# A change to a kernel

A Trainium2 kernel in raw Bass. Each change is traced through the code before it is run; then its result is given, and at the end why.

## The inputs

From the reference program:

~~~python
kernel_name = 'mk_sandwich_d2_jaxref_r8_b8f403'
~~~

The reference program's inputs, by name, type and shape:

~~~text
L0_attn_x: float32 [4, 1024, 128]
L0_attn_W_in: float32 [512, 128]
L0_attn_conv_w: float32 [256, 1, 3]
L0_attn_conv_b: float32 [256]
L0_attn_W_xproj: float32 [40, 256]
L0_attn_W_dt: float32 [256, 8]
L0_attn_b_dt: float32 [256]
L0_attn_A_log: float32 [256, 16]
L0_attn_D: float32 [256]
L0_attn_W_out: float32 [128, 256]
L0_ffn_gate_w: float32 [8, 128]
L0_ffn_W1: float32 [8, 128, 512]
L0_ffn_b1: float32 [8, 512]
L0_ffn_W2: float32 [8, 512, 128]
L0_ffn_b2: float32 [8, 128]
L0_ffn_sW1: float32 [128, 512]
L0_ffn_sb1: float32 [512]
L0_ffn_sW2: float32 [512, 128]
L0_ffn_sb2: float32 [128]
L1_attn_Wq: float32 [128, 512]
L1_attn_Wkv: float32 [128, 1024]
L1_attn_Wout: float32 [512, 128]
L1_attn_lambda_q1: float32 [32]
L1_attn_lambda_k1: float32 [32]
L1_attn_lambda_q2: float32 [32]
L1_attn_lambda_k2: float32 [32]
L1_attn_gamma: float32 [64]
L1_ffn_ln1_w: float32 [128]
L1_ffn_ln1_b: float32 [128]
L1_ffn_ln2_w: float32 [128]
L1_ffn_ln2_b: float32 [128]
L1_ffn_smha_sim: float32 [128, 8]
L1_ffn_smha_gates: float32 [8]
L1_ffn_q_proj: float32 [8, 128, 128]
L1_ffn_k_proj: float32 [8, 128, 128]
L1_ffn_v_proj: float32 [8, 128, 128]
L1_ffn_o_proj: float32 [8, 128, 128]
L1_ffn_moe_sim: float32 [128, 8]
L1_ffn_moe_gates: float32 [8]
L1_ffn_w1: float32 [8, 128, 128]
L1_ffn_w2: float32 [8, 128, 128]
~~~

## The kernel

This version passes the check below. Parts that the changes do not touch are left out, as marked.

~~~python
import math
from contextlib import ExitStack
import numpy as np
import concourse.bass as bass
from concourse import mybir
F32 = mybir.dt.float32
F16 = mybir.dt.float16
BF16 = mybir.dt.bfloat16
U32 = mybir.dt.uint32
ALU = mybir.AluOpType
ACT = mybir.ActivationFunctionType
AX = mybir.AxisListType.X
NB, T, C = 4, 1024, 128
NT = T // 128
LAMBDA_INIT = 0.8 - 0.6 * math.exp(-0.3)
PARAMS = {
    "x": (NB * T, C), "winT": (128, 512), "convw": (128, 2, 3), "convb": (128, 2),
    "wx": (128, 2, 104), "wdt": (8, 256), "bdt": (128, 2), "alog": (128, 2, 16), "dcol": (128, 2),
    "woT": (128, 2, 128),
    "gwT": (128, 8), "w1": (128, 9, 512), "b1": (128, 9, 4), "w2": (128, 9, 4, 128), "b2": (9, 128),
    "wqk": (128, 1024), "wv": (128, 512), "wout": (128, 4, 128), "lam": (4, 32), "gam": (128, 1),
    "lnp": (4, 128), "sims": (128, 2, 8), "gates": (2, 8),
# ... lines 23 to 25 left out
class Step:
    def __init__(self, queue, emit, after, sem=None):
        self.queue, self.emit, self.after, self.sem = queue, emit, after, sem
        self.awaited, self.count = False, 0
class Slot:
    def __init__(self, ap):
        self.ap, self.free = ap, []
class Ring:
    def __init__(self, aps):
        self.slots, self.n = [Slot(a) for a in aps], 0
    def take(self):
        s = self.slots[self.n % len(self.slots)]
        self.n += 1
        return s
def flat(xs):
    out = []
    for x in xs:
        if isinstance(x, (list, tuple)):
            out += flat(x)
        elif x is not None:
            out.append(x)
    return out
def program(nc, d, out, phases="MFAD"):
    ctx = ExitStack()
    with ctx:
        def sb(name, shape, dt=F32):
            return ctx.enter_context(nc.sbuf_tensor(name, shape, dt))[tuple(slice(None) for _ in shape)]
        def sem(name):
            return ctx.enter_context(nc.semaphore(name))
        ps = [ctx.enter_context(nc.psum_tensor(f"ps{i}", [128, 1024], F32)) for i in range(4)]
        bank = [Slot(ps[i // 2][:, 512 * (i % 2):512 * (i % 2) + 512]) for i in range(8)]
        queues = {q: [] for q in ("pe", "act", "dve", "pool", "sp")}
        own = {q: sem("s_" + q) for q in queues}
        def add(q, emit, *after, sem=None):
            s = Step(q, emit, flat(after), sem)
            for a in s.after:
                a.awaited = True
            queues[q].append(s)
            return s
        def mm(o, l, r, st, sp, *after):
            return add("pe", lambda e: e.matmul(o, l, r, start=st, stop=sp), *after)
        def tr(o, i, idn, *after):
            return add("pe", lambda e: e.transpose(o, i, idn), *after)
        def act(o, i, f, *after, bias=0.0, scale=1.0, acc=None):
            if f == ACT.Copy:
                return add("act", lambda e: e.activation(o, i, f, scale=scale), *after)
            return add("act", lambda e: e.activation(o, i, f, bias=bias, scale=scale, accum_out=acc), *after)
        def tt(o, a, b, op, *after, q="dve"):
            return add(q, lambda e: e.tensor_tensor(o, a, b, op), *after)
        def ts(o, a, s1, s2, op0, op1, *after, q="dve"):
            if op1 is None:
                return add(q, lambda e: e.tensor_scalar(o, a, s1, None, op0), *after)
            return add(q, lambda e: e.tensor_scalar(o, a, s1, s2, op0, op1), *after)
        def stt(o, a, s, b, op0, op1, *after):
            return add("dve", lambda e: e.scalar_tensor_tensor(out=o, in0=a, scalar=s, in1=b, op0=op0, op1=op1),
                       *after)
        def cp(o, a, *after, q="dve"):
            return add(q, lambda e: e.tensor_copy(o, a), *after)
        def red(o, a, op, *after, negate=False):
            return add("dve", lambda e: e.tensor_reduce(o, a, AX, op, negate=negate), *after)
        def recip(o, a, *after):
            return add("dve", lambda e: e.reciprocal(o, a), *after)
        def dma(o, i, s, *after, q="sp"):
            return add(q, lambda e: e.dma_start(o, i), *after, sem=s)
        def fill(o, v, *after, q="dve"):
            return add(q, lambda e: e.memset(o, v), *after)
        X = sb("X", [128, 32, 128])
# ... lines 93 to 95 left out
        SEL = sb("sel", [128, 4096], BF16)
# ... lines 97 to 107 left out
        BIG = sb("BIG", [128, 9216])
        WB = sb("WB", [128, 9216])
# ... lines 110 to 112 left out
        def load(dst, name, view=None):
            consts.append(dma(dst, d[name] if view is None else view, s_c))
# ... lines 115 to 130 left out
        K = consts[-1]
# ... lines 132 to 156 left out
        def transposes(src, deps, dstslot, banks, ev="act"):
            fr = dstslot.free
            toks = []
            n = len(src)
            for h in range((n + 3) // 4):
                bk = banks[h % len(banks)]
                m = min(4, n - 4 * h)
                t = [tr(bk.ap[:, 128 * j:128 * j + 128], src[4 * h + j], ident[:, :], deps[4 * h + j], K,
                        bk.free) for j in range(m)]
                o, i = dstslot.ap[:, 512 * h:512 * h + 128 * m], bk.ap[:, 0:128 * m]
                if ev == "act":
                    c = act(o, i, ACT.Copy, t[-1], fr)
                else:
                    c = cp(o, i, t[-1], fr)
                bk.free = [c]
                toks.append(c)
            return toks, t[-1]
        def split(hi, lo, src, scale, deps, free):
            t1 = act(hi, src, ACT.Copy, deps, free, scale=scale)
            return t1, stt(lo, src, scale, hi, ALU.mult, ALU.subtract, t1)
        def transposes_split(src, deps, dst, free, banks):
            toks = []
            n = len(src)
            for h in range((n + 3) // 4):
                bk = banks[h % len(banks)]
                m = min(4, n - 4 * h)
                t = [tr(bk.ap[:, 128 * j:128 * j + 128], src[4 * h + j], ident[:, :], deps[4 * h + j], K,
                        bk.free) for j in range(m)]
                c = slice(512 * h, 512 * h + 128 * m)
                t1, t2 = split(dst[:, 0, c], dst[:, 1, c], bk.ap[:, 0:128 * m], XS, t[-1], free)
                bk.free = [t2]
                toks.append([t1, t2])
            return toks, t[-1]
        def product(o, w, x, st, sp, *after):
            mm(o, w[0], x[0], st, False, *after)
            mm(o, w[0], x[1], False, False, *after)
            return mm(o, w[1], x[0], False, sp, *after)
        XS, WS = 16.0, 256.0
        BACK = 1.0 / (XS * WS)
        def tiles_of(b):
            return [X[:, 8 * b + j, :] for j in range(8)]
        def residual(src, deps, b, src_slots, q="dve"):
            s = ln_buf.take()
            o = yield from layernorm(src, deps, [s.ap[:, j, :] for j in range(8)], s.free)
            for sl in src_slots:
                sl.free = [o[-1]]
            r = tt(X[:, 8 * b:8 * b + 8, :], X[:, 8 * b:8 * b + 8, :], s.ap[:, :, :], ALU.add, o[-1], xtok[b], q=q)
            s.free = [r]
            xtok[b] = [r]
            return r
        MA = sb("MA", [128, 5 * 2048 + 2052])
# ... lines 208 to 210 left out
        BC = sb("bc", [128, 3072], BF16)
# ... lines 212 to 215 left out
        A_OK = ts(aneg[:, :], aneg[:, :], -1.0, None, ALU.mult, None, a1)
        S_OK = []
# ... lines 218 to 222 left out
        def mamba(b):
            B = bank[0:4]
# ... lines 225 to 321 left out
            def row(n, k):
                for h in range(2):
                    m = mm(ps[k][:, 512 * h:512 * h + 512], sel[:, 16 * k + n, :], bc[:, 0, 512 * h:512 * h + 512],
                           True, True, bcok, S_OK, B[2 * k].free, B[2 * k + 1].free)
                return m
            def decay(n):
                da = [big.take() for _ in range(2)]
                return da, [act(da[c].ap, dl[:, c, :], ACT.Exp, dd[c], da[c].free, A_OK,
                                scale=aneg[:, 16 * c + n:16 * c + n + 1]) for c in range(2)]
# ... lines 331 to 336 left out
                def scan(c):
                    o, a0 = db[c].ap, da[c].ap
                    return add("dve", lambda e: e.tensor_tensor_scan(o, a0, o, 0.0, ALU.mult, ALU.add),
                               ta[c], tb[c])
# ... lines 341 to 387 left out
        HR = sb("HR", [128, 4096])
        OS = sb("OS", [128, 256])
# ... lines 390 to 408 left out
        UC = 1.1
        DC = 1.1
        def moe(b):
            MB, YB = bank[4:6], bank[6:8]
# ... lines 413 to 423 left out
            for j in range(8):
                c = slice(128 * j, 128 * j + 128)
                m = product(bk.ap[:, 8 * j:8 * j + 8], (xp[:, 0, c], xp[:, 1, c]), (gw[:, 0, :], gw[:, 1, :]), True,
                            True, xt, WF, bk.free)
            gs = gbuf.take()
            g = gs.ap
            G = lambda i: g[:, :, 8 * i:8 * i + 8]
            lg = ts(G(0), bk.ap[:, 0:64].rearrange("p (j e) -> p j e", e=8), BACK, None, ALU.mult, None, m, gs.free)
            bk.free = [lg]
            yield 2
# ... lines 434 to 445 left out
            for h in range(2):
                bk = YB[h]
                for j in range(4):
                    m = tr(bk.ap[0:9, 128 * j:128 * j + 128], comb[:, 4 * h + j, :], ident[:, :], c3, c4, bk.free)
                ct = act(combT[:, 512 * h:512 * h + 512], bk.ap[0:9, :], ACT.Copy, m, cfree)
                bk.free = [ct]
            yield 2
# ... lines 453 to 455 left out
            def down(k):
                h, e = plan[k]
                hs, bk = hid.pop(k), YB[k % 2]
                for j in range(4):
                    o = bk.ap[:, 128 * j:128 * j + 128]
                    if e == 8:
                        mm(o, combT[:, 512 * h + 128 * j:512 * h + 128 * j + 128], b2[:, :], True, False, ct,
                           bk.free)
                    for f in range(4):
                        m = mm(o, hs[f][0].ap[:, 128 * j:128 * j + 128], w2[:, e, f, :], f == 0 and e != 8, f == 3,
                               hs[f][1], bk.free)
                    if j < 3:
# ... lines 468 to 471 left out
            def combine(k):
                h, e = plan[k]
                bk, m = YB[k % 2], got[k]
                if e == 8:
                    t = act(ac.ap[:, 4 * h:4 * h + 4, :], bk.ap.rearrange("p (j c) -> p j c", c=128), ACT.Copy,
                            m, ac.free)
                    for j in range(4):
                        accs[4 * h + j] = t
                else:
                    for j in range(4):
                        J = 4 * h + j
# ... lines 483 to 485 left out
            hid, got = {}, {}
            for k, (h, e) in enumerate(plan + [(None, None)] * 2):
                if k < 18:
                    hid[k] = []
                    for f in range(4):
                        bk = MB[f % 2]
                        c, x = slice(128 * f, 128 * f + 128), slice(512 * h, 512 * h + 512)
                        m = product(bk.ap, (w1[:, 0, e, c], w1[:, 1, e, c]), (xp[:, 0, x], xp[:, 1, x]), True, True,
                                    xt[h], bk.free, WF, W_F)
                        hb = hr.take()
                        t = act(hb.ap, bk.ap, ACT.Gelu, m, hb.free, bias=small["b1"][:, e, f:f + 1], scale=BACK)
                        bk.free = [t]
                        hid[k].append((hb, t))
# ... lines 499 to 510 left out
        WA = {}
        wqk = WB[:, 0:1024]
        wv = WB[:, 1024:1536]
        wout = WB[:, 1536:2048].rearrange("p (c n) -> p c n", c=4)
        lsc = sb("lsc", [128, 8])
        def attention_setup():
            j1 = tt(BIG[:, 0:32], lam[:, 0, :], lam[:, 1, :], ALU.mult, K, [s.free for s in big.slots])
            j2 = tt(BIG[:, 32:64], lam[:, 2, :], lam[:, 3, :], ALU.mult)
            r1 = red(lsc[:, 0:1], BIG[:, 0:32], ALU.add, j1)
            r2 = red(lsc[:, 1:2], BIG[:, 32:64], ALU.add, j2)
            x = act(lsc[:, 2:4], lsc[:, 0:2], ACT.Exp, r1, r2)
            y = tt(lsc[:, 4:5], lsc[:, 3:4], lsc[:, 2:3], ALU.subtract, x)
            z = ts(lsc[:, 5:6], lsc[:, 4:5], -LAMBDA_INIT, None, ALU.add, None, y)
            w = ts(wout, wout, small["gam"][:, 0:1], 1.0 - LAMBDA_INIT, ALU.mult, ALU.mult, WA["w"])
            WA["lam"], WA["wout"] = z, w
            WA["free"] = [r1, r2]
        def score_operands(b, g):
            xs, xt = WA["x", b]
            st = WA["stack"].take()
            st.ready = []
            for w in range(2):
                hl = WA["hl"].take()
                hi, lo = hl.ap[:, 0, :], hl.ap[:, 1, :]
                tl = []
                sc = 32 ** -0.5 if w == 0 else 1.0
                for h in range(2):
                    bk = WA["ob"].take()
                    m = mm(bk.ap, wqk[:, 512 * w + 128 * g:512 * w + 128 * g + 128],
                           xs.ap[:, 512 * h:512 * h + 512], True, True, xt[h], bk.free, WA["w"])
                    t1 = act(hi[:, 512 * h:512 * h + 512], bk.ap, ACT.Copy, m, hl.free, scale=sc)
                    yield
                    t2 = stt(lo[:, 512 * h:512 * h + 512], bk.ap, sc, hi[:, 512 * h:512 * h + 512], ALU.mult,
                             ALU.subtract, t1)
                    bk.free = [t2]
# ... lines 545 to 547 left out
                for hh in range(4):
                    for r in range(3):
                        part = lo if r == 2 - w else hi
                        dm = dma(st.ap[32 * r:32 * r + 32, w, hh, :], part[32 * hh:32 * hh + 32, :],
                                 WA["dsem"][st.k][w], tl, st.free)
                hl.free = [dm]
                st.ready.append(dm)
                yield
            V = WA["V"].take()
            V.ready = []
            for h in range(2):
                bk = WA["ob"].take()
                for j in range(4):
                    m = mm(bk.ap[:, 128 * j:128 * j + 128], xs.ap[:, 512 * h + 128 * j:512 * h + 128 * j + 128],
                           wv[:, 128 * g:128 * g + 128], True, True, xt, bk.free)
                t = act(V.ap[:, 4 * h:4 * h + 4, :], bk.ap.rearrange("p (j n) -> p j n", j=4), ACT.Copy, m, V.free)
                bk.free = [t]
                V.ready.append(t)
# ... lines 566 to 568 left out
            if g == 3:
                xs.free = [m]
            WA["ops", b, g] = (st, V)
        def attention_norm(b):
            s = ln_buf.take()
            src = tiles_of(b)
            sr = st_ring.take()
            st, fr = sr.ap, sr.free
            a = []
            for j in range(8):
                a.append(add("dve", (lambda j: lambda e: e.bn_stats(st[:, j, 0:6], src[j]))(j), xtok[b], fr))
            yield
            g = [add("dve", (lambda j: lambda e: e.bn_aggr(st[:, j, 6:8], st[:, j, 0:6]))(j), a[j])
                 for j in range(8)]
            e1 = ts(st[:, :, 8:9], st[:, :, 7:8], 1e-5, None, ALU.add, None, g[-1], q="pool")
            e2 = tt(st[:, :, 9:10], st[:, :, 8:9], half[:, 0, 0:8].rearrange("p (n o) -> p n o", o=1),
                    ALU.pow, e1, H0, q="pool")
            yield
            o = [ts(s.ap[:, j, :], src[j], st[:, j, 6:7], st[:, j, 9:10], ALU.subtract, ALU.mult, e2, s.free)
                 for j in range(8)]
            sr.free = [o[-1]]
            WA["n", b] = (s, o)
            yield
        def attention_turn(b):
            s, o = WA["n", b]
            xs = xT_ring.take()
            xt = []
            for h in range(2):
                bk = WA["ob"].take()
                t = [tr(bk.ap[:, 128 * j:128 * j + 128], s.ap[:, 4 * h + j, :], ident[:, :], o[4 * h + j], K,
                        bk.free) for j in range(4)]
                xt.append(act(xs.ap[:, 512 * h:512 * h + 512], bk.ap, ACT.Copy, t[-1], xs.free))
                bk.free = [xt[-1]]
                yield
                if h == 0:
                    yield
            s.free = [t[-1]]
            WA["x", b] = (xs, xt)
        def preparation():
            def at(u, g):
                yield u
                for _ in g:
                    yield 0
# ... lines 612 to 614 left out
            for b in range(NB):
                for g in range(1, 4):
                    yield from at(64 * b + 16 * (g - 1), score_operands(b, g))
                    if g > 1 and b + 1 < NB:
                        yield from at(0, attention_norm(b + 1) if g == 2 else attention_turn(b + 1))
                if b + 1 < NB:
                    yield from at(64 * b + 48, score_operands(b + 1, 0))
        def attention_tail(b, O, ot):
# ... lines 623 to 625 left out
            def a0(i):
                sq = WA["sq"].take()
                q[i] = [sq, tt(sq.ap, o[:, i, :], o[:, i, :], ALU.mult, ot[i], sq.free, q="pool")]
            def a1(i):
                rb = WA["rb"].take()
                sq, t = q[i]
                t = red(rb.ap[:, 0, :], sq.ap.rearrange("p (h d) -> p h d", d=64), ALU.add, t, rb.free)
                sq.free = [t]
                t = ts(rb.ap[:, 1, :], rb.ap[:, 0, :], 1.0 / 64, None, ALU.mult, None, t, q="pool")
                t = tt(rb.ap[:, 2, :], rb.ap[:, 1, :], half[:, 1, 0:8], ALU.pow, t, H1, q="pool")
                t = ts(rb.ap[:, 3, :], rb.ap[:, 2, :], 1e-8, None, ALU.add, None, t, q="pool")
                q[i] = [rb, t]
            def a2(i):
                rb, t = q[i]
                t = recip(rb.ap[:, 4, :], rb.ap[:, 3, :], t)
                t = tt(o[:, i, :].rearrange("p (h d) -> p h d", d=64), o[:, i, :].rearrange("p (h d) -> p h d", d=64),
                       rb.ap[:, 4, :].rearrange("p (h o) -> p h o", o=1).to_broadcast([128, 8, 64]), ALU.mult, t)
                rb.free = [t]
                q[i] = t
            def a3(i):
                os = WA["oT"].take()
                bk = WA["ob"].take()
                for c in range(4):
                    x = tr(bk.ap[:, 128 * c:128 * c + 128], o[:, i, 128 * c:128 * c + 128], ident[:, :], q[i], bk.free)
                tk = act(os.ap, bk.ap, ACT.Copy, x, os.free)
                bk.free = [tk]
                q[i] = [os, tk, x]
            def a4(i):
                os, tk, x = q[i]
                bk = WA["ob"].take()
                for c in range(4):
                    m = mm(bk.ap[:, 0:128], os.ap[:, 128 * c:128 * c + 128], wout[:, c, :], c == 0, c == 3, tk,
                           WA["wout"], bk.free)
                os.free = [m]
                deps.append(act(y.ap[:, i, :], bk.ap[:, 0:128], ACT.Copy, m, y.free))
                bk.free = [deps[-1]]
                q[i] = x
            for k in range(8 + 4):
# ... lines 664 to 672 left out
                if 0 <= k - 3 < 8:
                    yield 0, True
                    a3(k - 3)
                if 0 <= k - 4 < 8:
                    yield 0, True
                    a4(k - 4)
            O.free = [q[7]]
# ... lines 680 to 682 left out
        def attention():
            units = [(b, g, i, pp) for b in range(NB) for g in range(4) for i in range(8) for pp in range(2)]
            per = 64
            O, ots, extra, rec = {}, {}, [], {}
            def scores(n, s_):
                b, g, i, pp = units[n]
                r = rec[n]
                st, L = r["st"], r["L"].ap
                hh = 2 * pp + s_
                Sp = ps[s_]
                b0, b1 = bank[2 * s_], bank[2 * s_ + 1]
                for h in range(2):
                    m = mm(Sp[:, 512 * h:512 * h + 512], st.ap[0:96, 0, hh, 128 * i:128 * i + 128],
                           st.ap[0:96, 1, hh, 512 * h:512 * h + 512], True, True, st.ready, b0.free, b1.free)
                mx = red(L[:, 2 * s_ + pp:2 * s_ + pp + 1], Sp[:, :], ALU.max, m, r["L"].free, negate=True)
                pb = WA["P"].take()
                t = act(pb.ap, Sp[:, :], ACT.Exp, mx, pb.free, bias=L[:, 2 * s_ + pp:2 * s_ + pp + 1],
                        acc=L[:, 4 + 2 * s_ + pp:5 + 2 * s_ + pp])
                b0.free = b1.free = [t]
                st.free = [m]
                r["P"].append(pb)
                r["e"].append(t)
            def sums(n):
                r, q = rec[n], rec[n - 1]
                L = r["L"].ap
                r["r"] = q["r"] = recip(L[:, 8:12], L[:, 4:8], r["e"], q["e"])
                c = tt(L[:, 12:14], L[:, 4:6], L[:, 10:12], ALU.mult, r["r"], q="pool")
                r["c"] = q["c"] = ts(L[:, 14:16], L[:, 12:14], lsc[:, 5:6], None, ALU.mult, None, c, WA["lam"],
                                     q="pool")
            def difference(n):
                r = rec[n]
                L, P, pp = r["L"].ap, r["P"], n % 2
                a, z, c = P[0].ap, P[1].ap, L[:, 14 + pp:15 + pp]
                x = ts(z[:, W:1024], z[:, W:1024], c, None, ALU.mult, None, r["c"], q="pool")
                x = tt(a[:, W:1024], a[:, W:1024], z[:, W:1024], ALU.add, x, q="pool")
                y = stt(a[:, 0:W], z[:, 0:W], c, a[:, 0:W], ALU.mult, ALU.add, r["c"])
                P[1].free = [x, y]
                r["D"] = [y] * (W // 128) + [x] * (8 - W // 128)
            def turn(n):
                r = rec[n]
                D = r["P"][0].ap
                dt_ = r["DT"] = WA["DT"].take()
                for k in range(8):
                    x = tr(ps[2][:, 128 * k:128 * k + 128], D[:, 128 * k:128 * k + 128], ident[:, :], r["D"][k],
                           bank[4].free, bank[5].free)
                e = act(dt_.ap, ps[2][:, :], ACT.Copy, x, dt_.free)
                bank[4].free = bank[5].free = [e]
                r["tk"] = e
                r["P"][0].free = [x]
            def weigh(n):
                b, g, i, pp = units[n]
                r = rec[n]
                V = r["V"]
                ob = bank[6]
                for k in range(8):
                    y = mm(ob.ap[64 * pp:64 * pp + 64, 0:128], V.ap[:, k, 64 * pp:64 * pp + 64],
                           r["DT"].ap[:, 128 * k:128 * k + 128], k == 0, k == 7, r["tk"], V.ready, ob.free)
                r["DT"].free = [y]
                r["y"] = y
                V.free = [y]
            def gather(n):
                os = WA["os"].take()
                e = act(os.ap, bank[6].ap[:, 0:128], ACT.Copy, rec[n]["y"], rec[n - 1]["y"], os.free)
                bank[6].free = [e]
                rec[n]["os"] = (os, e)
# ... lines 748 to 769 left out
            N = len(units)
            W, TL = 768, 4
# ... lines 772 to 774 left out
            def advance(n):
                nonlocal want
                if want is None or want > n:
                    return False
                want = next(prep, None)
                return True
            def tail(odd):
                if not extra:
                    return
                b, g, (i, ob) = extra[0]
                if settled[b] <= i and i or (ob and not odd):
                    return
                v = next(g, None)
                if v is None:
                    extra.pop(0)
                else:
                    extra[0][2] = v
            for n in range(N + 8):
                if 0 <= n - 6 < N and n % 2 == 1:
                    gather(n - 6)
                if n < N:
                    b, g, i, pp = units[n]
                    if i == 0 and pp == 0:
                        while ("ops", b, g) not in WA:
                            assert advance(n)
                        st, V = WA["ops", b, g]
                    rec[n] = {"st": st, "V": V, "L": WA["l"].take() if pp == 0 else rec[n - 1]["L"], "P": [], "e": []}
                    scores(n, 0)
                if 0 <= n - 1 < N and n % 2 == 0:
                    sums(n - 1)
                if 0 <= n - TL < N:
                    turn(n - TL)
                if n < N:
                    scores(n, 1)
                if 0 <= n - 7 < N and n % 2 == 0:
                    settle(n - 7)
                if 0 <= n - TL - 1 < N:
                    weigh(n - TL - 1)
                if 0 <= n - 2 < N:
                    difference(n - 2)
                advance(n)
                tail(n % 2 == 1)
                if n % 64 < 8 or n % 64 > 52:
                    tail(n % 2 == 1)
            assert want is None
            WA["ob"].slots = [bank[i] for i in (7, 0, 1, 2, 3)]
            while extra:
                tail(True)
        wqkv3 = WB[:, 0:3072].rearrange("p (a e h) -> p a e h", a=3, e=8)
        wo3 = WB[:, 3072:4096].rearrange("p (e h) -> p e h", e=8)
        w13 = WB[:, 4096:5120].rearrange("p (e h) -> p e h", e=8)
        w23 = WB[:, 5120:6144].rearrange("p (e h) -> p e h", e=8)
        simn = sb("simn", [128, 2, 8])
        sgm = sb("sgm", [128, 2, 8])
        ones = sb("ones", [128, 128])
        WD = {}
        ones_t = fill(ones[:, :], 1.0)
        def experts_setup():
            sq = tt(lsq[:, 0:16], small["sims"][:, :, :].rearrange("p a e -> p (a e)"),
                    small["sims"][:, :, :].rearrange("p a e -> p (a e)"), ALU.mult, K)
            m = mm(bank[0].ap[:, 0:16], ones[:, :], lsq[:, 0:16], True, True, sq, ones_t, bank[0].free)
            a = act(lsq[:, 16:32], bank[0].ap[:, 0:16], ACT.Copy, m)
            bank[0].free = [a]
            p = tt(lsq[:, 32:48], lsq[:, 16:32], half[:, 1, 0:16], ALU.pow, a, H1, q="pool")
            q_ = ts(lsq[:, 48:64], lsq[:, 32:48], 1e-12, None, ALU.max, None, p)
            r = recip(lsq[:, 32:48], lsq[:, 48:64], q_)
            WD["sim"] = tt(simn[:, :, :].rearrange("p a e -> p (a e)"),
                           small["sims"][:, :, :].rearrange("p a e -> p (a e)"), lsq[:, 32:48], ALU.mult, r)
            e1 = act(sgm[:, :, :].rearrange("p a e -> p (a e)"), gts[:, :, :].rearrange("p a e -> p (a e)"), ACT.Exp,
                     K, scale=-1.0)
            e2 = ts(sgm[:, :, :], sgm[:, :, :], 1.0, None, ALU.add, None, e1)
            WD["sgm"] = recip(sgm[:, :, :], sgm[:, :, :], e2)
        lsq = sb("lsq", [128, 64])
        def affine_ln(src, deps, w, dst, free):
            o = yield from layernorm(src, deps, [dst[:, j, :] for j in range(8)], free)
            wb = lnp[:, w:w + 1, :].to_broadcast([128, 8, 128])
            bb = lnp[:, w + 1:w + 2, :].to_broadcast([128, 8, 128])
            t = tt(dst, dst, wb, ALU.mult, o, K)
            return tt(dst, dst, bb, ALU.add, t)
        def gating(n1, dep, n1T, dT, which, bk, gs, scratch):
            g = gs.ap
            G = lambda i: g[:, :, 8 * i:8 * i + 8]
# ... lines 857 to 865 left out
            for j in range(8):
                m = mm(bk.ap[:, 8 * j:8 * j + 8], n1T[:, 128 * j:128 * j + 128], simn[:, which, :], True, True,
                       dT, bk.free, WD["sim"])
            l1 = tt(G(0), bk.ap[:, 0:64].rearrange("p (j e) -> p j e", e=8),
                    G(7)[:, :, 3:4].to_broadcast([128, 8, 8]), ALU.mult, m, r)
            bk.free = [l1]
            WD["logits"] = m
            l2 = tt(G(0), G(0), sgm[:, which:which + 1, :].to_broadcast([128, 8, 8]), ALU.subtract, l1, WD["sgm"])
            t0, t1, a = top2(G(0), l2, G(2), G(3), G(1), G(4), gs.free)
            oh = tt(G(2), G(2), G(3), ALU.add, t0, t1)
# ... lines 876 to 883 left out
            yield 2
            e = tt(G(5), G(5), G(3), ALU.mult, e, mk)
            sm = red(G(7)[:, :, 6:7], G(5), ALU.add, e)
            sm = recip(G(7)[:, :, 7:8], G(7)[:, :, 6:7], sm)
            return G(6), tt(G(6), G(5), G(7)[:, :, 7:8].to_broadcast([128, 8, 8]), ALU.mult, sm)
        OFF = 20
        YQ = 0.9
        YA = 1.0
        YO = 0.9
        YM = 0.8
        def soft(b, k):
            R = WD["stream"][k]
            hs, n1, q1, k1, v1, xs, gs, L = (R[x] for x in ("hs", "n1", "q", "k", "v", "xT", "g", "L"))
            B, S0, S1 = bank[4 * k:4 * k + 4], ps[2 * k], ps[2 * k + 1]
            n1t = [n1.ap[:, j, :] for j in range(8)]
            hst = [hs.ap[:, j, :] for j in range(8)]
            o = yield from layernorm(tiles_of(b), [xtok[b]] * 8, hst, hs.free)
            yield 2
            t1 = yield from affine_ln(hst, o, 0, n1.ap, n1.free)
            yield 3
            xt, last = transposes(n1t, [t1] * 8, xs, B[0:2])
            yield 2
            rw, rt = yield from gating(n1.ap, t1, xs.ap, xt, 0, B[2], gs, big.take())
            xs.free = [WD["logits"]]
            yield 3
            for h in range(2):
                qb, kb, vb = B[0:3]
                def scaled(e):
                    sc = R["sc"].take()
                    ss = tt(sc.ap.rearrange("p (j c) -> p j c", c=128), n1.ap[:, 4 * h:4 * h + 4, :],
                            rw[:, 4 * h:4 * h + 4, e:e + 1].to_broadcast([128, 4, 128]), ALU.mult, rt, t1, sc.free,
                            q="pool")
                    sT = R["sT"].take()
                    tk, last = transposes([sc.ap[:, 128 * j:128 * j + 128] for j in range(4)], [ss] * 4, sT, [B[3]])
                    sc.free = [last]
                    return sT, tk
                nxt = scaled(0)
                yield 1
                for e in range(8):
                    sT, tk = nxt
                    if e < 7:
                        nxt = scaled(e + 1)
                    mm(qb.ap, wqkv3[:, 0, e, :], sT.ap, e == 0, e == 7, tk, WD["w"], qb.free)
                    yield YQ
                    mk_ = mm(kb.ap, wqkv3[:, 1, e, :], sT.ap, e == 0, e == 7, kb.free)
                    yield YQ
                    for j in range(4):
                        mv = add("pe", (lambda j, e, s_: lambda en: en.matmul(
                            vb.ap[:, 128 * j:128 * j + 128], s_.ap[:, 128 * j:128 * j + 128], wqkv3[:, 2, e, :],
                            start=(e == 0 and j == 0), stop=(e == 7), skip_group_check=True))(j, e, sT), vb.free)
                    sT.free = [mv]
                    yield 1.5 * YQ
                tq = act(q1.ap[:, 512 * h:512 * h + 512], qb.ap, ACT.Copy, mk_, q1.free, scale=128 ** -0.5)
                tk_ = act(k1.ap[:, 512 * h:512 * h + 512], kb.ap, ACT.Copy, mk_, k1.free)
                tv = act(v1.ap[:, 4 * h:4 * h + 4, :], vb.ap.rearrange("p (j c) -> p j c", c=128), ACT.Copy, mv,
                         v1.free)
                qb.free, kb.free, vb.free = [tq], [tk_], [tv]
            qk = [tq, tk_]
            lf = R["Lfree"]
            atk = []
            b0, b1 = B[0:2]
            def scores(i):
                w = 128 * (i + 1)
                for h in range((w + 511) // 512):
                    ww = min(512, w - 512 * h)
                    m = mm(S0[:, 512 * h:512 * h + ww], q1.ap[:, 128 * i:128 * i + 128],
                           k1.ap[:, 512 * h:512 * h + ww], True, True, qk, b0.free, b1.free)
                return m
            rl = {}
            def weighed(i):
                z = ts(n1.ap[:, i, :], B[3].ap[:, 0:128], L[:, 24 + i:25 + i], None, ALU.mult, None, y, rl[i])
                B[3].free = [z]
                atk.append(z)
            m = scores(0)
            for i in range(8):
                w = 128 * (i + 1)
                dg = tt(S0[:, 128 * i:128 * i + 128], S0[:, 128 * i:128 * i + 128], tri[:, :], ALU.add, m)
                mx = red(L[:, i:i + 1], S0[:, 0:w], ALU.max, dg, lf, negate=True)
                pb = WD["P"].take()
                t = act(pb.ap[:, 0:w], S0[:, 0:w], ACT.Exp, mx, pb.free, bias=L[:, i:i + 1],
                        acc=L[:, 16 + i:17 + i])
                b0.free = b1.free = [t]
                if i:
                    weighed(i - 1)
                yield 1.5 * YA
                if i < 7:
                    m = scores(i + 1)
                rl[i] = recip(L[:, 24 + i:25 + i], L[:, 16 + i:17 + i], t)
                pt = WD["PT"].take()
                tk, last = transposes([pb.ap[:, 128 * x:128 * x + 128] for x in range(i + 1)], [t] * (i + 1), pt,
                                      [B[2]])
                pb.free = [last]
                yield 1
                for x in range(i + 1):
                    y = mm(B[3].ap[:, 0:128], pt.ap[:, 128 * x:128 * x + 128], v1.ap[:, x, :], x == 0, x == i, tk, tv,
                           B[3].free)
                pt.free = [y]
                yield (1 + 0.2 * i) * YA
            weighed(7)
            q1.free = k1.free = [m]
            v1.free = [y]
            R["Lfree"] = [atk[-1]]
            xt, last = transposes(n1t, atk, xs, B[0:2])
            n1.free = [last]
            yield 1
            ht = [None] * 8
            om = {}
            for j in range(9):
                if j < 8:
                    pp = (S0, S1)[j % 2]
                    c0, c1 = B[2 * (j % 2):2 * (j % 2) + 2]
                    for h in range(2):
                        om[j] = mm(pp[:, 512 * h:512 * h + 512], xs.ap[:, 128 * j:128 * j + 128],
                                   wo3[:, 4 * h:4 * h + 4, :].rearrange("p e c -> p (e c)"), True, True, xt, c0.free,
                                   c1.free)
                        yield YO
                if j == 0:
                    continue
                j, m = j - 1, om[j - 1]
                pp = (S0, S1)[j % 2]
                c0, c1 = B[2 * (j % 2):2 * (j % 2) + 2]
                t = None
                for e in range(8):
                    t = stt(hs.ap[:, j, :], pp[:, 128 * e:128 * e + 128], rw[:, j, e:e + 1], hs.ap[:, j, :], ALU.mult,
                            ALU.add, m, t)
                c0.free = c1.free = [t]
                ht[j] = t
            xs.free = [m]
            gs.free = [t]
            t1 = yield from affine_ln(hst, ht, 2, n1.ap, n1.free)
            yield 3
            xt, last = transposes(n1t, [t1] * 8, xs, B[0:2])
            rw, rt = yield from gating(n1.ap, t1, xs.ap, xt, 1, B[2], gs, big.take())
            n1.free = [rt, last]
            yield 3
            accs = list(ht)
            plan = [(h, e) for h in range(2) for e in range(8)]
            hid, got = {}, {}
            for k in range(18):
                if k < 16:
                    h, e = plan[k]
                    bk = B[k % 2]
                    m = mm(bk.ap, w13[:, e, :], xs.ap[:, 512 * h:512 * h + 512], True, True, xt[h], bk.free)
                    hb = hr.take()
                    th = act(hb.ap, bk.ap, ACT.Gelu, m, hb.free)
                    bk.free = [th]
                    hid[k] = (hb, th)
                    xs.free = [m]
                if k > 1:
                    h, e = plan[k - 2]
                    bk = B[2 + k % 2]
                    for j in range(4):
                        J = 4 * h + j
# ... lines 1037 to 1040 left out
                if 1 <= k <= 16:
# ... lines 1042 to 1044 left out
                    for j in range(4):
                        m2 = mm(bk.ap[:, 128 * j:128 * j + 128], hb.ap[:, 128 * j:128 * j + 128], w23[:, e, :], True,
                                True, th, bk.free)
                    hb.free = [m2]
                    got[k - 1] = m2
                yield YM
            gs.free = [accs[-1]]
            yield from residual(hst, accs, b, [hs])
            outs.append(dma(ov[:, 8 * b:8 * b + 8, :], X[:, 8 * b:8 * b + 8, :], s_o, xtok[b]))
            yield 3
        def run(g):
            for _ in g:
                pass
        def chain(*gs):
            for g in gs:
                yield from g
        def merge(*streams):
            live = [[t0, i, g] for i, (t0, g) in enumerate(streams)]
            while live:
                s = min(live)
                c = next(s[2], None)
                if c is None:
                    live.remove(s)
                else:
                    s[0] += c
        W_F = None
        w_sem, w2_sem = sem("w_sem"), sem("w2_sem")
        if "F" in phases:
            w1d = d["w1"].rearrange("p e f -> p (e f)")
            dma(HR[:, :], w1d[:, 0:4096], w_sem)
            last = dma(acc_r.slots[0].ap.rearrange("p j c -> p (j c)")[:, 0:512], w1d[:, 4096:4608], w_sem)
            WF = []
            for e in range(9):
                src = hr.slots[e].ap if e < 8 else acc_r.slots[0].ap.rearrange("p j c -> p (j c)")[:, 0:512]
                WF += split(w1[:, 0, e, :], w1[:, 1, e, :], src, WS, last, None)
                (hr.slots[e] if e < 8 else acc_r.slots[0]).free = [WF[-1]]
            WF += split(gw[:, 0, :], gw[:, 1, :], small["gwT"][:, :], WS, K, None)
            W_F = dma(WB[:, 4608:9216], d["w2"].rearrange("p e f h -> p (e f h)"), w2_sem)
        def barrier_tokens():
            return [q[-1] for k, q in queues.items() if k != "sp" and q]
        if "M" in phases and "F" in phases:
            merge((0, chain(*(mamba(b) for b in range(NB)))), (0, chain(*(moe(b) for b in range(NB)))))
        elif "M" in phases:
# ... lines 1088 to 1091 left out
        if "A" in phases:
            bt = barrier_tokens()
            w_sem2 = sem("w_sem2")
            dma(wqk, d["wqk"], w_sem2, bt)
            dma(wv, d["wv"], w_sem2)
            WA["w"] = dma(WB[:, 1536:2048], d["wout"].rearrange("p c n -> p (c n)"), w_sem2)
            WA["dsem"] = [[sem(f"dq{i}{j}") for j in range(2)] for i in range(2)]
            def sl(ap):
                s = Slot(ap)
                s.free = list(bt)
                return s
            def rg(aps):
                r = Ring([])
                r.slots = [sl(a) for a in aps]
                return r
            stv = [BIG[:, 4096 * i:4096 * i + 4096].bitcast(F16).rearrange("p (w h t) -> p w h t", w=2, h=4)
                   for i in range(2)]
            WA["stack"] = rg(stv)
            for i, x in enumerate(WA["stack"].slots):
                x.k = i
            WA["hl"] = rg([x.bitcast(F16).rearrange("p (a t) -> p a t", a=2)
                           for x in (BIG[:, 8192:9216], WB[:, 4096:5120])])
            WA["V"] = rg([WB[:, 2048 + 1024 * i:3072 + 1024 * i].rearrange("p (j n) -> p j n", j=8) for i in range(2)])
            WA["P"] = rg([WB[:, 6144 + 1024 * i:7168 + 1024 * i] for i in range(3)]
                         + [MA[:, 1024 * i:1024 * i + 1024] for i in range(3)]
                         + [SEL[:, 2048 * i:2048 * i + 2048].bitcast(F32) for i in range(2)]
                         + [WB[:, 5120:6144], BC[:, 0:2048].bitcast(F32)])
            WA["os"] = rg([OS[:, 128 * i:128 * i + 128] for i in range(2)])
            WA["DT"] = rg([MA[:, 3072 + 1024 * i:4096 + 1024 * i] for i in range(2)])
            WA["O"] = [sl(MA[:, 5120:9216].rearrange("p (i n) -> p i n", i=8)),
                       sl(HR[:, :].rearrange("p (i n) -> p i n", i=8))]
            WA["oT"] = rg([MA[:, 9216 + 512 * i:9728 + 512 * i] for i in range(2)])
            WA["sq"] = rg([MA[:, 10240 + 512 * i:10752 + 512 * i] for i in range(2)])
            WA["rb"] = rg([MA[:, 11264 + 40 * i:11304 + 40 * i].rearrange("p (a b) -> p a b", b=8) for i in range(3)])
            WA["l"] = rg([MA[:, 11904 + 16 * i:11920 + 16 * i] for i in range(8)])
            WA["ob"] = Ring([])
            WA["ob"].slots = [bank[7]]
            attention_setup()
            WA["stack"].slots[0].free += WA["free"]
            attention()
        if "D" in phases:
            bt = barrier_tokens()
            w_sem3 = sem("w_sem3")
            dma(WB[:, 0:3072], d["wqkv3"].rearrange("p a e h -> p (a e h)"), w_sem3, bt)
            dma(WB[:, 3072:4096], d["wo3"].rearrange("p e h -> p (e h)"), w_sem3)
            dma(WB[:, 4096:5120], d["w13"].rearrange("p e h -> p (e h)"), w_sem3)
            WD["w"] = dma(WB[:, 5120:6144], d["w23"].rearrange("p e h -> p (e h)"), w_sem3)
            def sl(ap):
                s = Slot(ap)
                s.free = list(bt)
                return s
            def rg(aps):
                r = Ring([])
                r.slots = [sl(a) for a in aps]
                return r
            for s in big.slots + hr.slots:
                s.free = s.free + list(bt)
            j8 = lambda ap: ap.rearrange("p (j c) -> p j c", c=128)
            big.slots = big.slots[0:2]
            at_ = lambda k: BIG[:, 1024 * k:1024 * k + 1024]
            WD["stream"] = []
            for k in range(2):
                m0 = 5120 * k
                r = {x: sl(MA[:, m0 + 1024 * i:m0 + 1024 * i + 1024]) for i, x in enumerate(("hs", "n1", "q", "k", "v"))}
                for x in ("hs", "n1", "v"):
                    r[x].ap = j8(r[x].ap)
                r["sc"] = rg([at_(2 + k)[:, 512 * i:512 * i + 512] for i in range(2)])
                r["sT"] = rg([at_(4 + k)[:, 512 * i:512 * i + 512] for i in range(2)])
                r["g"] = sl(at_(7)[:, 512 * k:512 * k + 512].rearrange("p (j n) -> p j n", j=8))
                r["L"] = at_(8)[:, 32 * k:32 * k + 32]
                r["Lfree"] = bt
                r["xT"] = xT_ring.slots[k]
                WD["stream"].append(r)
            WD["P"] = rg([WB[:, 6144:7168], WB[:, 7168:8192]])
            WD["PT"] = rg([WB[:, 8192:9216], at_(6)])
            experts_setup()
            s_o = sem("s_o")
            ov = out.rearrange("(n p) c -> p n c", p=128)
            outs = []
            merge((0, chain(soft(0, 0), soft(2, 0))), (OFF, chain(soft(1, 1), soft(3, 1))))
        else:
            s_o = sem("s_o")
            ov = out.rearrange("(n p) c -> p n c", p=128)
            outs = [dma(ov[:, 8 * b:8 * b + 8, :], X[:, 8 * b:8 * b + 8, :], s_o, xtok[b]) for b in range(NB)]
        sems = {}
        for q, steps in queues.items():
            n = 0
            for s in steps:
                if s.sem is not None:
                    sems[id(s.sem)] = s.count = sems.get(id(s.sem), 0) + 16
                elif s.awaited:
                    n += 1
                    s.count = n
        block = ctx.enter_context(nc.Block())
        def play(q, e):
            seen = {}
            for s in queues[q]:
                need = {}
                for a in s.after:
                    k = a.sem if a.sem is not None else own[a.queue]
                    if a.count > need.get(id(k), (0,))[0]:
                        need[id(k)] = (a.count, k)
                for i, (v, k) in need.items():
                    if v > seen.get(i, 0):
                        e.wait_ge(k, v)
                        seen[i] = v
                ins = s.emit(e)
                if s.sem is not None:
                    ins.then_inc(s.sem, 16)
                elif s.awaited:
                    ins.then_inc(own[q], 1)
        @block.tensor
        def _(e):
            play("pe", e)
        @block.scalar
        def _(e):
            play("act", e)
        @block.vector
        def _(e):
            play("dve", e)
        @block.gpsimd
        def _(e):
            play("pool", e)
        @block.sync
        def _(e):
            play("sp", e)
            e.wait_ge(s_o, 16 * len(outs))
def layout(i):
# ... lines 1220 to 1240 left out
    r["wout"] = a["L1_attn_Wout"].reshape(4, 128, 128).transpose(1, 0, 2)
    r["lam"] = np.stack([a["L1_attn_lambda_" + k] for k in ("q1", "k1", "q2", "k2")])
    r["gam"] = np.concatenate([a["L1_attn_gamma"]] * 2)[:, None]
    r["lnp"] = np.stack([a["L1_ffn_ln1_w"], a["L1_ffn_ln1_b"], a["L1_ffn_ln2_w"], a["L1_ffn_ln2_b"]])
    r["sims"] = np.stack([a["L1_ffn_smha_sim"], a["L1_ffn_moe_sim"]], 1)
    r["gates"] = np.stack([a["L1_ffn_smha_gates"], a["L1_ffn_moe_gates"]])
    r["wqkv3"] = np.stack([a["L1_ffn_q_proj"], a["L1_ffn_k_proj"], a["L1_ffn_v_proj"]]).transpose(2, 0, 1, 3)
    r["wo3"] = a["L1_ffn_o_proj"].transpose(1, 0, 2)
    r["w13"] = a["L1_ffn_w1"].transpose(1, 0, 2)
    r["w23"] = a["L1_ffn_w2"].transpose(1, 0, 2)
# ... lines 1251 to 1254 left out
def kernel(**inputs):
    import concourse.bacc as _bacc
    from concourse.bass_utils import run_bass_kernel_spmd as _run
    nc = _bacc.Bacc("TRN2", target_bir_lowering=False, num_devices=1)
    arrays = layout(inputs)
    d = {k: nc.dram_tensor(k + "_dram", v.shape, mybir.dt.from_np(v.dtype), kind="ExternalInput").ap()
         for k, v in arrays.items()}
    o = nc.dram_tensor("out_dram", (NB * T, C), F32, kind="ExternalOutput").ap()
    program(nc, d, o)
    r = _run(nc, [{k + "_dram": v for k, v in arrays.items()}], core_ids=[0])
    return r.results[0]["out_dram"].reshape(NB, T, C)
~~~

## The check

Each version is built for the chip and then run in the instruction-level simulator with its race detector on. The run must end, and the outputs must be finite and agree with the reference within bounds. A version can fail by a data race, a semaphore race, a deadlock, NaN or inf, wrong values, a read of memory that it has not written, or a refusal by the build. The simulator fills memory that was never written with NaN and refuses most reads of bytes that still belong to an earlier tile.

## Change 1, to the kernel above

~~~diff
--- before.py
+++ after.py
@@ -820,7 +820,7 @@
             WA["ob"].slots = [bank[i] for i in (7, 0, 1, 2, 3)]
             while extra:
                 tail(True)
-        wqkv3 = WB[:, 0:3072].rearrange("p (a e h) -> p a e h", a=3, e=8)
+        wqkv3 = WB[:, 0:3072].bitcast(F16).rearrange("p (k a e h) -> p k a e h", k=2, a=3, e=8)
         wo3 = WB[:, 3072:4096].rearrange("p (e h) -> p e h", e=8)
         w13 = WB[:, 4096:5120].rearrange("p (e h) -> p e h", e=8)
         w23 = WB[:, 5120:6144].rearrange("p (e h) -> p e h", e=8)
@@ -914,29 +914,36 @@
                             rw[:, 4 * h:4 * h + 4, e:e + 1].to_broadcast([128, 4, 128]), ALU.mult, rt, t1, sc.free,
                             q="pool")
                     sT = R["sT"].take()
-                    tk, last = transposes([sc.ap[:, 128 * j:128 * j + 128] for j in range(4)], [ss] * 4, sT, [B[3]])
+                    p = sT.ap.bitcast(F16).rearrange("p (a t) -> p a t", a=2)
+                    tk, last = transposes_split([sc.ap[:, 128 * j:128 * j + 128] for j in range(4)], [ss] * 4, p,
+                                                sT.free, [B[3]])
                     sc.free = [last]
-                    return sT, tk
+                    return sT, p, tk
                 nxt = scaled(0)
                 yield 1
                 for e in range(8):
-                    sT, tk = nxt
+                    sT, p, tk = nxt
+                    x = (p[:, 0, :], p[:, 1, :])
+                    w = lambda a: (wqkv3[:, 0, a, e, :], wqkv3[:, 1, a, e, :])
                     if e < 7:
                         nxt = scaled(e + 1)
-                    mm(qb.ap, wqkv3[:, 0, e, :], sT.ap, e == 0, e == 7, tk, WD["w"], qb.free)
+                    product(qb.ap, w(0), x, e == 0, e == 7, tk, WD["wqkv"], qb.free)
                     yield YQ
-                    mk_ = mm(kb.ap, wqkv3[:, 1, e, :], sT.ap, e == 0, e == 7, kb.free)
+                    mk_ = product(kb.ap, w(1), x, e == 0, e == 7, kb.free)
                     yield YQ
                     for j in range(4):
-                        mv = add("pe", (lambda j, e, s_: lambda en: en.matmul(
-                            vb.ap[:, 128 * j:128 * j + 128], s_.ap[:, 128 * j:128 * j + 128], wqkv3[:, 2, e, :],
-                            start=(e == 0 and j == 0), stop=(e == 7), skip_group_check=True))(j, e, sT), vb.free)
+                        for q_, (k_, l_) in enumerate(((0, 0), (0, 1), (1, 0))):
+                            mv = add("pe", (lambda o, s_, w_, st, sp: lambda en: en.matmul(
+                                o, s_, w_, start=st, stop=sp, skip_group_check=True))(
+                                vb.ap[:, 128 * j:128 * j + 128], p[:, k_, 128 * j:128 * j + 128],
+                                wqkv3[:, l_, 2, e, :], (e, j, q_) == (0, 0, 0), (e, q_) == (7, 2)), vb.free)
                     sT.free = [mv]
                     yield 1.5 * YQ
-                tq = act(q1.ap[:, 512 * h:512 * h + 512], qb.ap, ACT.Copy, mk_, q1.free, scale=128 ** -0.5)
-                tk_ = act(k1.ap[:, 512 * h:512 * h + 512], kb.ap, ACT.Copy, mk_, k1.free)
+                tq = act(q1.ap[:, 512 * h:512 * h + 512], qb.ap, ACT.Copy, mk_, q1.free,
+                         scale=128 ** -0.5 * BACK)
+                tk_ = act(k1.ap[:, 512 * h:512 * h + 512], kb.ap, ACT.Copy, mk_, k1.free, scale=BACK)
                 tv = act(v1.ap[:, 4 * h:4 * h + 4, :], vb.ap.rearrange("p (j c) -> p j c", c=128), ACT.Copy, mv,
-                         v1.free)
+                         v1.free, scale=BACK)
                 qb.free, kb.free, vb.free = [tq], [tk_], [tv]
             qk = [tq, tk_]
             lf = R["Lfree"]
@@ -994,7 +1001,7 @@
                     c0, c1 = B[2 * (j % 2):2 * (j % 2) + 2]
                     for h in range(2):
                         om[j] = mm(pp[:, 512 * h:512 * h + 512], xs.ap[:, 128 * j:128 * j + 128],
-                                   wo3[:, 4 * h:4 * h + 4, :].rearrange("p e c -> p (e c)"), True, True, xt, c0.free,
+                                   wo3[:, 4 * h:4 * h + 4, :].rearrange("p e c -> p (e c)"), True, True, xt, WD["w"], c0.free,
                                    c1.free)
                         yield YO
                 if j == 0:
@@ -1132,9 +1139,16 @@
         if "D" in phases:
             bt = barrier_tokens()
             w_sem3 = sem("w_sem3")
-            dma(WB[:, 0:3072], d["wqkv3"].rearrange("p a e h -> p (a e h)"), w_sem3, bt)
+            wq_sem = sem("wq_sem")
+            raw = WB[:, 6144:9216]
+            lw = dma(raw, d["wqkv3"].rearrange("p a e h -> p (a e h)"), wq_sem, bt)
             dma(WB[:, 3072:4096], d["wo3"].rearrange("p e h -> p (e h)"), w_sem3)
             dma(WB[:, 4096:5120], d["w13"].rearrange("p e h -> p (e h)"), w_sem3)
+            WD["wqkv"] = []
+            for a in range(3):
+                k = slice(1024 * a, 1024 * a + 1024)
+                WD["wqkv"] += split(*(wqkv3[:, y, a, :, :].rearrange("p e h -> p (e h)") for y in range(2)), raw[:, k],
+                                    WS, lw, None)
             WD["w"] = dma(WB[:, 5120:6144], d["w23"].rearrange("p e h -> p (e h)"), w_sem3)
             def sl(ap):
                 s = Slot(ap)
@@ -1164,6 +1178,8 @@
                 WD["stream"].append(r)
             WD["P"] = rg([WB[:, 6144:7168], WB[:, 7168:8192]])
             WD["PT"] = rg([WB[:, 8192:9216], at_(6)])
+            for x in WD["P"].slots + WD["PT"].slots:
+                x.free = x.free + WD["wqkv"]
             experts_setup()
             s_o = sem("s_o")
             ov = out.rearrange("(n p) c -> p n c", p=128)
~~~

### Trace

1. The hunks, in the diff's order.
- Hunk 1: `wqkv3` becomes an F16 view of `WB[:, 0:3072]` with axes (k=2, a=3, e=8, h=128).
- Hunk 2a: `scaled` views `sT.ap` as F16 `p` [128, 2, 512] and fills it by `transposes_split` through `B[3]`.
- Hunk 2b: the q and k matmuls become `product`, with `WD["wqkv"]` awaited in place of `WD["w"]`. The v matmuls become three per j. The evacuations gain `BACK`.
- Hunk 3: the `wo3` matmul now waits `WD["w"]`.
- Hunk 4: `lw` loads raw weights into `WB[:, 6144:9216]` on new semaphore `wq_sem`, and six split steps write `wqkv3`.
- Hunk 5: the `P` and `PT` slots get `WD["wqkv"]` added to `free`.

2. Hunk 1, sizes. 3072 fp32 columns bitcast to F16 give 6144 elements, and 2·3·8·128 = 6144. The view ends at column 3072, where `wo3` starts. A fixed `(k, a)` slice is 8·128 contiguous elements, so `"p e h -> p (e h)"` yields [128, 1024] on a 2048-byte run. The shapes fit `raw[:, k]` with `k = slice(1024 * a, 1024 * a + 1024)`, and the DRAM order "p (a e h)" puts matrix a at exactly that slice.

3. Hunk 4, who still uses the old bytes? `raw` covers attention's `P` slots at 6144 to 9216, and `wqkv3` covers `wqk`, `wv`, `wout` and the first `V` slot at 2048 to 3072. `lw = dma(raw, ..., wq_sem, bt)` waits for the last pe, act, dve and pool step. The first split step `act(hi, src, ACT.Copy, deps, ...)` has deps `lw`, so ACT writes `WB[:, 0:512]` only after SP passed `bt` and the load landed. The `stt` writing `lo` waits `t1`, which inherits that order. SP is absent from `bt`: its attention DMAs into the score stack are awaited by PE through `st.ready`, and the weight loads through `WA["w"]`, so they finished before the PE token. The old accesses are closed by `bt` on `lw`.

4. Semaphore values. `wq_sem` carries one DMA, count 16. `w_sem3` now carries wo3 (16), w13 (32) and w23 (48); `WD["w"]` is the last, count 48, which is the sum of all three full increments. The Trainium skill's DMA page warns that intermediate values of a shared semaphore do not show which bytes landed; no wait uses 16 or 32 here, only the total. SP issues wo3 and w13 after its own wait on `bt` for `lw`, so they inherit that wait in issue order.

5. Does the split hold legal operands? ACT Copy reads fp32 SBUF and writes F16 SBUF with scale 256. The `stt` reads `raw` and `hi`, both SBUF starting at partition 0, so the quadrant hazard of the Vector page does not arise. Outputs are F16 in SBUF, not PSUM, so the narrow PSUM write rule is not touched.

6. Hunk 5, may `P` or `PT` be overwritten before the split reads `raw`? `P` occupies 6144 to 8192 and `PT[0]` 8192 to 9216. The exp `act(pb.ap..., mx, pb.free, ...)` waits `pb.free`, which is `bt + WD["wqkv"]`: three ACT and three DVE tokens. `transposes` passes `fr = dstslot.free` to the copy into `PT`. The first use of each slot therefore follows the last DVE read of `raw`. Nothing else printed in phase D uses those columns.

7. Hunk 2a, first trips. `sT.ap` is 512 fp32 columns, 1024 F16, split a=2, t=512. In `transposes_split`, n=4, so h=0 only, `c = slice(0, 512)`, and both halves are fully written. Transposes remain fp32 into `B[3]`. ACT reads the bank (`t1`), then DVE reads it after `t1`, and `bk.free = [t2]` holds the next transposes. No two engines touch `B[3]` together. The `stt` has one PSUM input and one SBUF input, within the PSUM page's limit.

8. Ring `sT`, two slots. e=0 uses slot 0, and `scaled(1)` takes slot 1. At e=1, `scaled(2)` retakes slot 0 with `sT.free = [mv]` of e=0, already set at the end of that trip. At e=7 no new one is taken. For h=1, `scaled(0)` takes slot 0, last used by e=6, and its free is that trip's `mv`. The ACT write waits `free`, and the DVE write of `lo` follows through `t1`. Each is passed by `split(..., t[-1], free)`.

9. Hunk 2b, are both halves awaited? `tk` is `[[t1, t2]]`, and `flat` unnests it. In `product` all three matmuls receive `after`: x hi and lo both ready, all six weight tokens done. The k and v matmuls carry no `tk`, but PE passed those waits earlier in its own stream, on every trip, before k and v of that trip. `w` is a lambda over `e`; `w(1)` runs after a yield, while `e` is still the same trip. Later `w = 128 * (i + 1)` rebinds it after its last use.

10. Accumulation. For q, e=0: start on hi·hi, then two without; e=3: none starts; e=7: the last carries stop. Banks `qb` and `kb` are separate. For `vb`: start only at (0, 0, 0), clearing the bank's bits. j=1, q_=0 finds clear bits on its columns and overwrites; q_=1 and q_=2 add. Likewise j=2 and 3, and e=1 onwards adds. That is the PSUM page's idiom of one `first_mm` per bank with disjoint columns. The pairs (0,0), (0,1), (1,0) are x-hi·w-hi, x-hi·w-lo and x-lo·w-hi, as in `product`.

11. Scale. Products hold 16·256 = 4096 times the value; `BACK` is 1/4096, applied in `tq`, `tk_` and `tv`. `ACT.Copy` in `act` passes `scale`. Could F16 overflow? `scaled` forms normalized rows times routing weights, times 16, far below F16's top for ordinary values; weights times 256 need magnitudes above about 250 to overflow. The weight draws are not printed, and nothing suggests such values. The dropped lo·lo term is around 2^-22 relative.

12. Removed wait and hunk 3. `WD["w"]` left the q matmul, so who guards `wo3`, `w13`, `w23`? The `om[j]` matmul carries it, and each stream reaches `om[0]` before its `w13` and `w23` matmuls. PE is one queue, so the first stream's wait also covers the second. The `wo3` operand stays fp32 like `xs`.

13. Bank hand-over and cycles. After the e loop, `B[3].free = [t2]` is awaited by the first `y` matmul. Every dependency is a step added earlier in one global order, and `bt` was taken before the splits, so no queue waits on something queued behind it. `gating` and the expert combine are partly left out; the change alters neither.

14. Weighing. No fault was found. The riskiest new access is the reuse of raw weight columns by `P` and `PT`, closed by `x.free = x.free + WD["wqkv"]`; next is the moved `WD["w"]` wait, closed in the `om[j]` matmul. Remaining doubt lies in numerical range and unseen builder checks. The forecast is that the version passes.

Verdict before the run: it passes the check (chance of passing: 91 in 100).

### Result

The version passed the check.

## Why change 1 passed

A near version failed with a data race:

~~~text
RaceCondition: Single-core race (core 0)
READ(WB) without proper synchronization with prior op WRITE(WB) that updates w_sem3 to 16, but this READ only waited on w_sem3 >= 0. The prior op is SDMA packets on HWDGE queue of SP (qSPDynamicHW) engines 0,1,2,3,4,5,6,7,8,9,10,11,12,13,14,15 (#422 on engine 0).
Prior Instruction I-27410 :  SP DMACopy out=[dt.float32@WB_set+3072:[[9216, 128], [1, 1024]]] in=[dt.float32@wo3_dram_set:[[1024, 128], [1, 1024]]] queue=qSPDynamicHW mode=Copy oob_is_err=True cce_op=AluOpType.bypass single_packet=False ant_dge_precooked=True  update:S[w_sem3]+=16
[cut]
~~~

From that version to this one:

~~~diff
--- before.py
+++ after.py
@@ -1002,5 +1002,5 @@
                     for h in range(2):
                         om[j] = mm(pp[:, 512 * h:512 * h + 512], xs.ap[:, 128 * j:128 * j + 128],
-                                   wo3[:, 4 * h:4 * h + 4, :].rearrange("p e c -> p (e c)"), True, True, xt, c0.free,
+                                   wo3[:, 4 * h:4 * h + 4, :].rearrange("p e c -> p (e c)"), True, True, xt, WD["w"], c0.free,
                                    c1.free)
                         yield YO
~~~

The easiest break is the moved weight wait. Before the change the q matmul carried `WD["w"]`. Now it carries `WD["wqkv"]`, which rests on `wq_sem` through the splits and says nothing about `w_sem3`, where wo3, w13 and w23 land. In the printed lines no other step awaits `WD["w"]`, except the `om[j]` matmul, `True, True, xt, WD["w"], c0.free`. That token is the third DMA on `w_sem3`, count 48, which is the sum of all three full increments.

The near version differs by exactly that operand. Its message names the wo3 load, `SP DMACopy out=[dt.float32@WB_set+3072`, raising `w_sem3` to 16, and a read of WB that waited only on `w_sem3 >= 0`. The reading instruction is cut from the message; `om[j]`, which reads `wo3`, is likely. In the passing version PE waits there, and since PE issues in program order, the later `w13` and `w23` matmuls come after that wait.

The deciding rule comes from the DMA skill page and the message: a read of a DMA's bytes must be ordered after those bytes have landed, as it is by a wait for the full semaphore increment. In the kernel before the change the same `om[j]` lines needed no token, because the q matmul's `WD["w"]` stood earlier on PE.

On a chip. No chip run of this version is shown, and a pass in the simulator leaves that open.

The trace in hindsight. Step 12 decided it: it asks who guards `wo3`, `w13` and `w23` once the q matmul drops `WD["w"]`, and closes on `om[j]`. Step 4's counts hold: 16, 32 and 48 on `w_sem3`, and 16 on `wq_sem`. Step 6's six tokens, three ACT and three DVE, are right, as is step 8's reuse of slot 0 after e=6. The pass settles, for the check's inputs, step 14's doubts over numerical range and builder checks. Step 11 rested partly on weight draws that are not printed, and step 13 set aside `gating` and the expert combine as left out.

To carry over. When a change moves or replaces the wait that covers several loads on one semaphore, list every buffer those loads fill and check, for each, that its first reader on the consuming queue comes at or behind a wait that covers the full count.
